# A change to a kernel

A Trainium2 kernel in Tile for eight cores. Each change is traced through the code before it is run; then its result is given, and at the end why.

## The inputs

From the reference program:

~~~python
kernel_name = 'mk_conv_seq_d1_conv_nchw256_124839'
_drawn_inputs = setup_float32
def setup_float32(seed: int = 0):
    np.random.seed(seed)
    _w = jnp.asarray
    def _rec_inputs():
        import jax
        import jax.numpy as jnp
        _gk = jax.random.key(0)
        x = 7.22e-05 + 1 * jax.random.normal(jax.random.fold_in(_gk, 1), (32, 256, 32, 32), jnp.float32)
        return x
    x = _rec_inputs()
    def _L0_conv_setup():
        import jax, jax.numpy as jnp
        import numpy as np
        EPS = 1e-05
        GROUPS = 8
        def group_norm(x, w, b):
            B, C, H, W = x.shape
            xg = x.reshape(B, GROUPS, C // GROUPS, H, W)
            mu = xg.mean(axis=(2, 3, 4), keepdims=True)
            var = xg.var(axis=(2, 3, 4), keepdims=True)
            xn = ((xg - mu) * jax.lax.rsqrt(var + EPS)).reshape(B, C, H, W)
            return xn * w[None, :, None, None] + b[None, :, None, None]
        key = jax.random.key(0)
        ks = jax.random.split(key, 6)
        B, C, H, W = (32, 256, 32, 32)
        x = jax.random.normal(ks[0], (B, C, H, W), dtype=jnp.float32)
        norm_w = jnp.ones((C,), dtype=jnp.float32)
        norm_b = jnp.zeros((C,), dtype=jnp.float32)
        qkv_w = jax.random.normal(ks[1], (3 * C, C), dtype=jnp.float32) * C ** (-0.5)
        proj_w = jax.random.normal(ks[2], (C, C), dtype=jnp.float32) * C ** (-0.5)
        proj_b = jnp.zeros((C,), dtype=jnp.float32)
        return {'x': x, 'norm_w': norm_w, 'norm_b': norm_b, 'qkv_w': qkv_w, 'proj_w': proj_w, 'proj_b': proj_b}
    _L0_conv_all = _L0_conv_setup()
    _L0_conv_in = {k: v for k, v in _L0_conv_all.items() if k in ('norm_w', 'norm_b', 'qkv_w', 'proj_w', 'proj_b', )}
    del _L0_conv_all
    return {
        "x": x,
        "L0_conv_norm_w": _L0_conv_in["norm_w"],
        "L0_conv_norm_b": _L0_conv_in["norm_b"],
        "L0_conv_qkv_w": _L0_conv_in["qkv_w"],
        "L0_conv_proj_w": _L0_conv_in["proj_w"],
        "L0_conv_proj_b": _L0_conv_in["proj_b"],
    }
def setup_float32(seed=0):
    import zlib
    import numpy as np
    out = dict(_drawn_inputs(seed))
    spreads = {'L0_conv_norm_w': (1.0, 0.2), 'L0_conv_norm_b': (0.0, 0.1), 'L0_conv_proj_b': (0.0, 0.1)}
    factors = {}
    for name, (base, spread) in spreads.items():
        noise = np.random.default_rng([zlib.crc32(name.encode()), seed]).standard_normal(out[name].shape)
        drawn = base * np.exp(spread * noise) if base else spread * noise
        out[name] = jnp.asarray(drawn.astype(out[name].dtype))
    for name, factor in factors.items():
        out[name] = (out[name] * factor).astype(out[name].dtype)
    return out
def setup_inputs():
    return {k: jnp.asarray(v).astype(jnp.bfloat16) for k, v in setup_float32(0).items()}
~~~

## The kernel

This version passes the check below.

~~~python
import concourse.bass as bass
import concourse.tile as tile
from concourse import mybir
from concourse.kernels.custom_comms.operand import get_peer_info
from concourse.kernels.custom_comms.mesh import tile_mesh_allgather_device
from concourse.libnrt import ArmIdentity
BF16 = mybir.dt.bfloat16
F32 = mybir.dt.float32
I32 = mybir.dt.int32
ALU = mybir.AluOpType
ACT = mybir.ActivationFunctionType
ENG = mybir.EngineType
AX = mybir.AxisListType
NCORES = 8
C = 256
N = 1024
NIMG = 4
NH = 2
HN = N // NH
CT = 2
MT = N // 128
NS = MT // 2
EPS = 1e-5
SPLIT = (4, 5, 6, 7, 8, 9)
Z_HI = 2.0 ** 60
Z_LO = 2.0 ** -60
def input_shard_spec():
    return {"x": (("core_a", "core_b", "hbm"), None, None, None)}
def _phys_of_logical():
    return {ArmIdentity(k, n=128).logical: ArmIdentity(k, n=128).pa for k in range(128)}
def kernel(tc, ins, outs):
    nc = tc.nc
    x, out = ins["x"], outs[0]
    xv = x.rearrange("b (t p) h w -> b p t (h w)", p=128)
    xd = x.rearrange("b (t p) h w -> b t p (h w)", p=128)
    ov = out.rearrange("b (t p) h w -> b p t (h w)", p=128)
    orv = out.rearrange("(r i) (t p) h w -> i t p r (h w)", p=128, i=NIMG)
    phys = _phys_of_logical()
    blocks = [(i, h, 0, HN) for i in range(NIMG - 1) for h in range(NH)]
    blocks += [(NIMG - 1, h, q0, HN // 2) for h in range(NH) for q0 in (0, HN // 2)]
    NB = len(blocks)
    chunks = [(b, 0, CT) for b in range(NB) if b not in SPLIT]
    chunks += [(b, c2, 1) for b in SPLIT for c2 in range(CT)]
    chunks.sort()
    chunk_of = {(b, c0 + cn - 1): k for k, (b, c0, cn) in enumerate(chunks)}
    with (
        tc.sbuf_pool(name="const", bufs=1) as const,
        tc.sbuf_pool(name="xs", bufs=NIMG) as xs,
        tc.sbuf_pool(name="work", bufs=2) as work,
        tc.sbuf_pool(name="small", bufs=2) as small,
        tc.psum_pool(name="ps_s", bufs=2) as ps_s,
        tc.psum_pool(name="ps_o", bufs=2) as ps_o,
        tc.psum_pool(name="ps_g", bufs=2) as ps_g,
    ):
        recv = const.tile([128, NCORES - 1, NIMG, NH, CT, HN], BF16, name="recv")
        every = const.tile([128, NCORES, 1], F32, name="every")
        bad = const.tile([128, 1], F32, name="bad")
        with (
            tc.collective(
                replica_groups=[list(range(NCORES))], shared_outs=[recv[:], every[:]],
                sems=len(chunks) + 2
            ) as cc,
            tc.manual_schedule(engines={ENG.PE, ENG.DVE, ENG.Activation, ENG.SP, ENG.Pool}),
        ):
            xt = [xs.tile([128, NH, CT, HN], BF16, name="xt") for _ in range(NIMG)]
            wqkv = const.tile([128, 6, C], BF16, name="wqkv")
            wqkv_v = ins["L0_conv_qkv_w"].rearrange("(t p) c -> p t c", p=128)
            wp = const.tile([128, CT, C], BF16, name="wp")
            vecs = const.tile([128, 3, CT], BF16, name="vecs")
            def load_x(eng, i, h):
                eng.dma_start(out=xt[i][:, h], in_=xv[i][:, :, h * HN:(h + 1) * HN])
            nc.scalar.preload_act_table_set("natural_log_exp_and_others")
            for h in range(NH):
                for ct in range(CT):
                    nc.sync.dma_start(out=xt[0][:, h, ct], in_=xv[0][:, ct, h * HN:(h + 1) * HN])
            nc.sync.dma_start(out=wqkv[:, 0:4, :], in_=wqkv_v[:, 0:4, :])
            for k, nm in enumerate(("L0_conv_norm_w", "L0_conv_norm_b", "L0_conv_proj_b")):
                nc.sync.dma_start(
                    out=vecs[:, k, :], in_=ins[nm].rearrange("(t p) -> p t", p=128))
            nc.sync.dma_start(
                out=wp[:], in_=ins["L0_conv_proj_w"].rearrange("(t p) c -> p t c", p=128))
            nc.sync.dma_start(out=wqkv[:, 4:6, :], in_=wqkv_v[:, 4:6, :])
            for i in range(1, NIMG):
                for h in range(NH):
                    load_x(nc.sync, i, h)
            ones = const.tile([128, 512], BF16, name="ones")
            nc.vector.memset(ones[:], 1.0)
            ident = const.tile([128, 128], BF16, name="ident")
            nc.gpsimd.memset(ident[:], 0.0)
            nc.gpsimd.affine_select(
                out=ident[:], in_=ident[:], compare_op=ALU.not_equal, fill=1.0, base=0,
                pattern=[[-1, 128]], channel_multiplier=1)
            gmat = const.tile([128, 128], F32, name="gmat")
            nc.vector.memset(gmat[:], 0.0)
            for g in range(4):
                nc.vector.memset(gmat[32 * g:32 * g + 32, 32 * g:32 * g + 32], 1.0 / 64.0)
            mhalf = const.tile([128, CT], F32, name="mhalf")
            nc.vector.memset(mhalf[:], -0.5)
            zlim = const.tile([128, 2], F32, name="zlim")
            nc.gpsimd.memset(zlim[:, 0:1], -Z_HI)
            nc.gpsimd.memset(zlim[:, 1:2], Z_LO)
            eps = const.tile([128, 1], F32, name="eps")
            nc.gpsimd.memset(eps[:], EPS)
            vecf = const.tile([128, 3, CT], F32, name="vecf")
            def warm(k):
                ps = ps_s.tile([128, 2, HN], F32, name="s")
                for _ in range(k):
                    nc.tensor.matmul(ps[:, 0, :], ones[:, :128], ones[:], start=True, stop=True)
            hs, gs, vs, norms = {}, {}, {}, {}
            def norm_stats(i, h, cts=range(CT)):
                if i not in norms:
                    norms[i] = {"st": small.tile([128, NH, CT, 6], F32, name="st"),
                                "mv": small.tile([128, NH, CT, 2], F32, name="mv")}
                for ct in cts:
                    nc.vector.bn_stats(norms[i]["st"][:, h, ct, :], xt[i][:, h, ct, :])
            def norm_stats_act(i, h, ct):
                mv = norms[i]["mv"]
                junk = small.tile([128, HN], BF16, name="junk")
                nc.scalar.activation(junk[:], xt[i][:, h, ct, :], ACT.Square, scale=HN ** -0.5,
                                     accum_out=mv[:, h, ct, 1:2])
                nc.scalar.activation(junk[:], xt[i][:, h, ct, :], ACT.Identity, scale=1.0 / HN,
                                     accum_out=mv[:, h, ct, 0:1])
            def norm_aggr(h, ct):
                nc.vector.bn_aggr(norms[0]["mv"][:, h, ct], norms[0]["st"][:, h, ct])
            def norm_second(h, ct):
                mv = norms[0]["mv"][:, h, ct]
                nc.vector.scalar_tensor_tensor(mv[:, 1:2], mv[:, 0:1], mv[:, 0:1], mv[:, 1:2],
                                               ALU.mult, ALU.add)
            def norm_pre(i, eng):
                st = norms[i]["st"][:].rearrange("p h t s -> p (h t) s")
                mv = norms[i]["mv"][:].rearrange("p h t s -> p (h t) s")
                for k in range(NH * CT):
                    nc.vector.bn_aggr(mv[:, k, :], st[:, k])
                sq = small.tile([128, NH * CT], F32, name="sq")
                eng.tensor_tensor(sq[:], mv[:, :, 0], mv[:, :, 0], ALU.mult)
                eng.tensor_tensor(mv[:, :, 1], mv[:, :, 1], sq[:], ALU.add)
                mv = norms[i]["mv"]
                eng.tensor_tensor(mv[:, 0], mv[:, 0], mv[:, 1], ALU.add)
            def norm_mm(i, halves=1):
                ps = ps_g.tile([128, CT, 2], F32, name="ps")
                for h in range(halves):
                    nc.tensor.matmul(ps[:].rearrange("p t s -> p (t s)"), gmat[:],
                                     norms[i]["mv"][:, h].rearrange("p t s -> p (t s)"),
                                     start=h == 0, stop=h == halves - 1)
                norms[i]["ps"] = ps
            def norm_post(i, eng):
                gm = small.tile([128, CT, 2], F32, name="gm")
                nc.scalar.copy(gm[:], norms[i]["ps"][:])
                var = small.tile([128, CT], F32, name="var")
                eng.tensor_tensor(var[:], gm[:, :, 0], gm[:, :, 0], ALU.mult)
                eng.tensor_tensor(var[:], gm[:, :, 1], var[:], ALU.subtract)
                eng.tensor_scalar(var[:], var[:], 0.0, EPS, ALU.max, ALU.add)
                rstd = small.tile([128, CT], F32, name="rstd")
                nc.gpsimd.tensor_tensor(rstd[:], var[:], mhalf[:], ALU.pow)
                ab = small.tile([128, 2, CT], F32, name="ab")
                eng.tensor_tensor(ab[:, 0], rstd[:], vecf[:, 0], ALU.mult)
                eng.tensor_tensor(ab[:, 1], gm[:, :, 0], ab[:, 0], ALU.mult)
                eng.tensor_tensor(ab[:, 1], vecf[:, 1], ab[:, 1], ALU.subtract)
                norms[i]["ab"] = ab
                hs[i] = work.tile([128, CT, N], BF16, name="h_sb")
            def norm_post_first():
                gp = norms[0]["ps"]
                var = small.tile([128, CT], F32, name="var")
                sq = small.tile([128, CT], F32, name="sqm")
                nc.scalar.activation(sq[:], gp[:, :, 0], ACT.Square)
                nc.vector.tensor_tensor(var[:], gp[:, :, 1], sq[:], ALU.subtract)
                nc.vector.tensor_scalar(var[:], var[:], 0.0, None, ALU.max)
                lnv = small.tile([128, CT], F32, name="lnv")
                nc.scalar.activation(lnv[:], var[:], ACT.Ln, bias=eps[:])
                rstd = small.tile([128, CT], F32, name="rstd")
                nc.scalar.activation(rstd[:], lnv[:], ACT.Exp, scale=-0.5)
                mw = small.tile([128, CT], F32, name="mw")
                nc.vector.scalar_tensor_tensor(mw[:], gp[:, :, 0], -1.0, vecf[:, 0], ALU.mult,
                                               ALU.mult)
                nc.vector.tensor_copy(msb[:].rearrange("p t c -> p (t c)"), mps[:])
                ab = small.tile([128, 2, CT], F32, name="ab")
                nc.vector.tensor_tensor(ab[:, 0], rstd[:], vecf[:, 0], ALU.mult)
                for ct in range(CT):
                    nc.vector.scalar_tensor_tensor(
                        ab[:, 1, ct:ct + 1], mw[:, ct:ct + 1], rstd[:, ct:ct + 1],
                        vecf[:, 1, ct:ct + 1], ALU.mult, ALU.add)
                norms[0]["ab"] = ab
                hs[0] = work.tile([128, CT, N], BF16, name="h_sb")
            def norm_apply(i, ct, halves, on_act=False):
                ab = norms[i]["ab"]
                h0, h1 = halves
                o = hs[i][:, ct, h0 * HN:h1 * HN].rearrange("p (h n) -> p h n", h=h1 - h0)
                if on_act:
                    nc.scalar.activation(o, xt[i][:, h0:h1, ct, :], ACT.Identity,
                                         scale=ab[:, 0, ct:ct + 1], bias=ab[:, 1, ct:ct + 1])
                else:
                    nc.vector.tensor_scalar(o, xt[i][:, h0:h1, ct, :], ab[:, 0, ct:ct + 1],
                                            ab[:, 1, ct:ct + 1], ALU.mult, ALU.add)
            def gproj(i, k, evac, spare=False):
                if k == 0:
                    gs[i] = work.tile([128, CT, N], BF16, name="g_sb")
                h, c2 = divmod(k, CT)
                ps = (ps_o.tile([128, 512], F32, name="po") if spare else
                      ps_g.tile([128, 512], F32, name="ps"))
                for ct in range(CT):
                    nc.tensor.matmul(ps[:], msb[:, ct, c2 * 128:(c2 + 1) * 128],
                                     hs[i][:, ct, h * HN:(h + 1) * HN],
                                     start=ct == 0, stop=ct == 1)
                evac(gs[i][:, c2, h * HN:(h + 1) * HN], ps[:])
            def vproj(i, k, evac):
                if k == 0:
                    vs[i] = work.tile([128, MT, C], BF16, name="v_sb")
                ps = ps_g.tile([128, 512], F32, name="ps")
                for q in range(2):
                    mt = 2 * k + q
                    for ct in range(CT):
                        nc.tensor.matmul(ps[:, q * C:(q + 1) * C],
                                         hs[i][:, ct, mt * 128:(mt + 1) * 128],
                                         wvp[:, ct, :], start=ct == 0, stop=ct == 1)
                evac(vs[i][:, 2 * k:2 * k + 2, :].rearrange("p m c -> p (m c)"), ps[:])
            pts, pss, rzs, pzs, pos = {}, {}, {}, {}, {}
            def cols(b):
                i, h, q0, w = blocks[b]
                return i, h, slice(q0, q0 + w), w, 1024 // w
            def wide(dt, k, w, size, name):
                t = work.tile([128, size], dt, name=name)
                return t[:, :k * w].rearrange("p (k w) -> p k w", w=w)
            def scores(b, j):
                i, h, qs, w, kt = cols(b)
                if j == 0:
                    pts[b] = wide(BF16, MT, w, MT * HN, "pt")
                pt = pts[b]
                ps = ps_s.tile([128, kt, w], F32, name="s")
                for k in range(kt):
                    mt = kt * j + k
                    for ct in range(CT):
                        nc.tensor.matmul(ps[:, k, :], hs[i][:, ct, mt * 128:(mt + 1) * 128],
                                         gs[i][:, ct, h * HN + qs.start:h * HN + qs.stop],
                                         start=ct == 0, stop=ct == 1)
                nc.scalar.activation(pt[:, kt * j:kt * (j + 1), :], ps[:], ACT.Exp,
                                     scale=C ** -0.5)
            def tree(b, kt):
                while kt > 1:
                    kt //= 2
                    w = cols(b)[3]
                    s1 = wide(BF16, kt, w, HN, "s1")
                    nc.vector.tensor_tensor(s1[:], pss[b][:, 0:kt], pss[b][:, kt:2 * kt], ALU.add)
                    pss[b] = s1
            def keysum(b, j):
                w, kt = cols(b)[3:]
                pt = pts[b]
                if j == 1:
                    pss[b] = wide(BF16, kt, w, N, "sm")
                    nc.vector.tensor_tensor(pss[b][:], pt[:, 0:kt], pt[:, kt:2 * kt], ALU.add)
                elif j > 1:
                    nc.vector.tensor_tensor(pss[b][:], pss[b][:], pt[:, kt * j:kt * (j + 1)],
                                            ALU.add)
                if kt * (j + 1) == MT:
                    tree(b, kt)
            zbad = const.tile([128, NB, 2], F32, name="zbad")
            def zcheck(b):
                pz = pzs[b]
                for k in range(2):
                    junk = small.tile([128, HN], BF16, name="zjunk")
                    nc.scalar.activation(junk[:, :pz.shape[-1]], pz[:], ACT.Relu,
                                         scale=1.0 - 2.0 * k, bias=zlim[:, k:k + 1],
                                         accum_out=zbad[:, b, k:k + 1])
            def zsum(b, more=(), check=True):
                w = cols(b)[3]
                pz = ps_g.tile([128, w], F32, name="ps")
                parts = [pss[b][:, 0], *more]
                for k, part in enumerate(parts):
                    nc.tensor.matmul(pz[:], ones[:, :128], part, start=k == 0,
                                     stop=k == len(parts) - 1)
                lz = wide(F32, 1, w, HN, "lz")[:, 0]
                nc.scalar.activation(lz, pz[:], ACT.Ln)
                rz = wide(F32, 1, w, HN, "rz")[:, 0]
                nc.scalar.activation(rz, lz, ACT.Exp, scale=-1.0)
                rzs[b] = rz
                pzs[b] = pz
                if check:
                    zcheck(b)
            def pv(b, c2, m0, m1):
                i, h, qs, w, kt = cols(b)
                if m0 == 0:
                    pos[b, c2] = ps_o.tile([128, w], F32, name="po")
                for mt in range(m0, m1):
                    nc.tensor.matmul(pos[b, c2][:], vs[i][:, mt, c2 * 128:(c2 + 1) * 128],
                                     pts[b][:, mt, :], start=mt == 0, stop=mt == MT - 1)
            def finish(b, c2, eng=nc.vector):
                i, h, qs, w, kt = cols(b)
                t = wide(F32, 1, w, HN, "t")[:, 0]
                nc.vector.tensor_tensor(t, pos[b, c2][:], rzs[b], ALU.mult)
                o = xt[i][:, h, c2, qs]
                if b < NB - 2:
                    eng.scalar_tensor_tensor(o, t, vecf[:, 2, c2:c2 + 1], o, ALU.add, ALU.add)
                else:
                    eng.tensor_tensor(o, t, xpb[:, c2, qs], ALU.add)
                if (b, c2) in chunk_of:
                    send(chunk_of[b, c2])
            sent = cc.sems[len(chunks) + 1]
            def sends_done():
                for arm in tc.SwitchCoreId([ENG.Pool], n=128):
                    rank = arm.logical % NCORES
                    if rank != 0:
                        p = get_peer_info(arm.pa, phys[arm.logical - rank])
                        cc.wait_inc(sent, len(chunks) * bin(p.peer_dma_mask).count("1"),
                                    acquire_for_writing=[t[:] for t in xt], block_collective=True)
            def send(k):
                b, c0, cn = chunks[k]
                i, h, qs, w, kt = cols(b)
                cs = slice(c0, c0 + cn)
                for arm in tc.SwitchCoreId([ENG.Pool, ENG.SP], n=128):
                    rank = arm.logical % NCORES
                    dst = phys[arm.logical - rank]
                    if rank != 0:
                        p = get_peer_info(arm.pa, dst)
                        cc.remote_dma(
                            recv[:, rank - 1, i, h, cs, qs], xt[i][:, h, cs, qs], remote_sem=cc.sems[k],
                            local_sem=sent, pid=p.peer_pid, routing_id=p.peer_routing_id,
                            dma_engine_mask=p.peer_dma_mask)
                    else:
                        inc = sum(
                            bin(get_peer_info(phys[arm.logical + r], dst).peer_dma_mask).count("1")
                            for r in range(1, NCORES))
                        if k == 0:
                            cc.wait_entry_barrier(synchronizes=[])
                        ohs = slice(h * HN + qs.start, h * HN + qs.stop)
                        if b < NB - 2:
                            nc.sync.dma_start(out=ov[i][:, cs, ohs], in_=xt[i][:, h, cs, qs])
                        cc.wait_inc(cc.sems[k], inc, acquire=[recv[:, :, i, h, cs, qs]])
                        for c2 in range(c0, c0 + cn):
                            nc.sync.dma_start(out=orv[i, c2][:, 1:, ohs],
                                              in_=recv[:, :, i, h, c2, qs])
            act_evac = nc.scalar.copy
            dve_evac = nc.vector.tensor_copy
            warm(9)
            norm_stats(0, 0, (0,))
            norm_stats_act(0, 0, 1)
            norm_aggr(0, 0)
            norm_stats(0, 1, (0,))
            norm_second(0, 0)
            norm_stats(0, 1, (1,))
            norm_aggr(1, 0)
            norm_aggr(1, 1)
            norm_second(1, 0)
            norm_second(1, 1)
            norm_mm(0, NH)
            msb = const.tile([128, CT, C], BF16, name="msb")
            mps = ps_o.tile([128, 512], F32, name="po")
            for ct in range(CT):
                for ot in range(CT):
                    nc.tensor.matmul(mps[:, ct * C:(ct + 1) * C],
                                     wqkv[:, ot, ct * 128:(ct + 1) * 128],
                                     wqkv[:, 2 + ot, :], start=ot == 0, stop=ot == 1)
            nc.vector.tensor_copy(vecf[:], vecs[:])
            norm_post_first()
            wpt = const.tile([128, CT, C], BF16, name="wpt")
            pt_ = ps_g.tile([128, 1024], BF16, name="ps")
            for ot in range(CT):
                for c2 in range(CT):
                    nc.tensor.transpose(pt_[:, (2 * ot + c2) * 128:(2 * ot + c2 + 1) * 128],
                                        wp[:, c2, ot * 128:(ot + 1) * 128], ident[:])
            nc.scalar.copy(wpt[:].rearrange("p t c -> p (t c)"), pt_[:, :512])
            warm(5)
            norm_apply(0, 0, (0, 1))
            norm_apply(0, 1, (0, 1))
            norm_apply(0, 0, (1, 2), on_act=True)
            norm_apply(0, 1, (1, 2))
            for k in range(2):
                gproj(0, k, act_evac if k % 2 else dve_evac)
            wvp = const.tile([128, CT, C], BF16, name="wvp")
            ps = ps_o.tile([128, 512], F32, name="po")
            for ct in range(CT):
                for ot in range(CT):
                    nc.tensor.matmul(ps[:, ct * C:(ct + 1) * C],
                                     wqkv[:, 4 + ot, ct * 128:(ct + 1) * 128],
                                     wpt[:, ot, :], start=ot == 0, stop=ot == 1)
            nc.scalar.copy(wvp[:].rearrange("p t c -> p (t c)"), ps[:])
            for k in range(2, 4):
                gproj(0, k, act_evac if k % 2 else dve_evac, spare=k > 2)
            xpb = const.tile([128, CT, HN], F32, name="xpb")
            for c2 in range(CT):
                nc.gpsimd.tensor_scalar(xpb[:, c2], xt[NIMG - 1][:, NH - 1, c2],
                                        vecf[:, 2, c2:c2 + 1], None, ALU.add)
            for b in range(NB - 1):
                i, h, qs, w, kt = cols(b)
                ns = MT // kt
                nxt = i + 1
                first = h == 0 and qs.start == 0
                for j in range(ns):
                    scores(b, j)
                    if first and nxt < NIMG and j == (2 if b == 0 else 0):
                        norm_mm(nxt)
                        norm_post(nxt, nc.gpsimd)
                    s0, s1 = 4 * j // ns, 4 * (j + 1) // ns
                    for s in range(s0, s1):
                        if first:
                            vproj(i, s, act_evac)
                        elif nxt < NIMG:
                            for k in ((), (0,), (1,), (2, 3))[s] if b == 1 else (s,):
                                gproj(nxt, k, act_evac)
                        if b > 0:
                            c2, q = divmod(s, 2)
                            late = blocks[b - 1][3] < HN
                            if s == 1 and not late:
                                zsum(b - 1)
                            pv(b - 1, c2, q * 4, (q + 1) * 4)
                            if s == 1 and late:
                                zsum(b - 1)
                            if s == 1:
                                finish(b - 1, 0)
                    if first and nxt < NIMG:
                        if b == 0 and j < NH:
                            norm_stats(nxt, j)
                        if b == 0 and j == 1:
                            norm_pre(nxt, nc.gpsimd)
                        if j == 3 or b > 0 and j == 2:
                            for ct in range(CT) if b == 0 else (j - 2,):
                                norm_apply(nxt, ct, (0, NH))
                    elif not first and nxt + 1 < NIMG:
                        if j < NH:
                            norm_stats(nxt + 1, j)
                        elif j == NH:
                            norm_pre(nxt + 1, nc.gpsimd)
                    keysum(b, j)
                if b > 0:
                    finish(b - 1, 1)
            a, b = NB - 2, NB - 1
            half = MT // 2
            scores(b, 0)
            pv(a, 0, 0, MT)
            zsum(a, check=False)
            pss[b] = pts[b][:, :half]
            tree(b, half)
            finish(a, 0)
            scores(b, 1)
            zcheck(a)
            pv(a, 1, 0, MT)
            late = wide(BF16, half // 2, HN // 2, N, "sm")
            nc.vector.tensor_tensor(late, pts[b][:, half:half + half // 2],
                                    pts[b][:, half + half // 2:], ALU.add)
            finish(a, 1)
            pv(b, 0, 0, half)
            zsum(b, [late[:, m] for m in range(half // 2)], check=False)
            pv(b, 0, half, MT)
            finish(b, 0)
            zcheck(b)
            pv(b, 1, 0, MT)
            finish(b, 1)
            for b in (a, b):
                i, h, qs, w, kt = cols(b)
                ohs = slice(h * HN + qs.start, h * HN + qs.stop)
                for c2 in range(CT):
                    nc.scalar.dma_start(out=ov[i][:, c2, ohs], in_=xt[i][:, h, c2, qs])
            nc.vector.tensor_reduce(bad[:], zbad[:], AX.XY, ALU.max)
            cc.remote_dma_broadcast_einops(
                every[:], bad[:], remote_sem=cc.sems[len(chunks)], repeat="R p f -> S p R f")
            sends_done()
            cc.wait_inc(cc.sems[len(chunks)], 16, acquire=[every[:]])
            flag = const.tile([128, 2], F32, name="flag")
            nc.vector.tensor_reduce(flag[:, 0:1], every[:], AX.XY, ALU.max)
            flagi = const.tile([128, 1], I32, name="flagi")
            nc.vector.tensor_scalar(flagi[:], flag[:, 0:1], 0.0, None, ALU.is_gt)
        redo = nc.values_load(flagi[0:1, 0:1], min_val=0, max_val=1,
                              skip_runtime_bounds_check_because="the result of a comparison")
        with tc.If(redo, preferred_fallthrough_block=False):
            flat = recv[:].rearrange("p a b c d e -> p (a b c d e)")
            n = NH * CT * HN
            with tc.For_i(0, NIMG) as img:
                i = 0
                norms.clear()
                xf = xs.tile([128, CT, N], BF16, name="xt")
                xt[i] = xf[:].rearrange("p c (h n) -> p h c n", h=NH)
                for ct in range(CT):
                    nc.gpsimd.dma_start(
                        out=xf[:, ct],
                        in_=xd[bass.ds(img, 1), ct].rearrange("b p n -> p (b n)"))
                for h in range(NH):
                    norm_stats(i, h)
                norm_pre(i, nc.vector)
                norm_mm(i)
                norm_post(i, nc.vector)
                for ct in range(CT):
                    norm_apply(i, ct, (0, NH))
                for k in range(4):
                    gproj(i, k, dve_evac)
                    vproj(i, k, act_evac)
                with tc.For_i(0, N, 128) as q0:
                    qs = bass.ds(q0, 128)
                    ps = ps_s.tile([128, 2, HN], F32, name="s")
                    for k in range(2):
                        for ct in range(CT):
                            nc.tensor.matmul(ps[:, k, :], gs[i][:, ct, qs],
                                             hs[i][:, ct, k * HN:(k + 1) * HN],
                                             start=ct == 0, stop=ct == 1)
                    mx = small.tile([128, 4], F32, name="mx")
                    nc.vector.tensor_reduce(mx[:, 0:1], ps[:], AX.XY, ALU.max)
                    nc.vector.tensor_scalar(mx[:, 1:2], mx[:, 0:1], -(C ** -0.5), None, ALU.mult)
                    p_sb = work.tile([128, N], BF16, name="sm")
                    nc.scalar.activation(p_sb[:], ps[:].rearrange("p k q -> p (k q)"), ACT.Exp,
                                         scale=C ** -0.5, bias=mx[:, 1:2], accum_out=mx[:, 2:3])
                    nc.vector.reciprocal(mx[:, 3:4], mx[:, 2:3])
                    nc.vector.tensor_scalar(p_sb[:], p_sb[:], mx[:, 3:4], None, ALU.mult)
                    pt_ = ps_g.tile([128, N], BF16, name="ps")
                    for mt in range(MT):
                        nc.tensor.transpose(pt_[:, mt * 128:(mt + 1) * 128],
                                            p_sb[:, mt * 128:(mt + 1) * 128], ident[:])
                    pt = wide(BF16, MT, 128, MT * HN, "pt")
                    nc.scalar.copy(pt.rearrange("p m q -> p (m q)"), pt_[:])
                    po = ps_o.tile([128, CT, 128], F32, name="po")
                    for c2 in range(CT):
                        for mt in range(MT):
                            nc.tensor.matmul(po[:, c2], vs[i][:, mt, c2 * 128:(c2 + 1) * 128],
                                             pt[:, mt, :], start=mt == 0, stop=mt == MT - 1)
                        nc.vector.scalar_tensor_tensor(
                            xf[:, c2, qs], po[:, c2], vecf[:, 2, c2:c2 + 1], xf[:, c2, qs],
                            ALU.add, ALU.add)
                nc.gpsimd.tensor_copy(flat[:, bass.ds(img * n, n)],
                                      xf[:].rearrange("p c n -> p (c n)"))
            for i in range(NIMG):
                a = NIMG * n + (i % 3) * NCORES * n
                got = flat[:, a:a + NCORES * n].rearrange("p (r f) -> p r f", r=NCORES)
                tile_mesh_allgather_device(
                    tc, got, flat[:, i * n:(i + 1) * n], "R p f -> S p R f",
                    replica_groups=[list(range(NCORES))])
                got = got.rearrange("p r (c n) -> p r c n", c=CT)
                for c2 in range(CT):
                    nc.gpsimd.dma_start(out=orv[i, c2], in_=got[:, :, c2])
~~~

## The check

Each version is built for the chip and then run in the instruction-level simulator with its race detector on. The run must end, and the outputs must be finite and agree with the reference within bounds. A version can fail by a data race, a semaphore race, a deadlock, NaN or inf, wrong values, a read of memory that it has not written, or a refusal by the build. The simulator fills memory that was never written with NaN and refuses most reads of bytes that still belong to an earlier tile. Tile gives a tile its slot at its first write; tiles of one tag take their slots in the order in which the code first writes them, while other ready work may be reordered; a deadlock over slots is found when the kernel is built.

## Change 1, to the kernel above

~~~diff
--- before.py
+++ after.py
@@ -234,16 +234,25 @@
                                          start=ct == 0, stop=ct == 1)
                 nc.scalar.activation(pt[:, kt * j:kt * (j + 1), :], ps[:], ACT.Exp,
                                      scale=C ** -0.5)
-            def tree(b, kt):
+            def tree(b, kt, name="s1"):
                 while kt > 1:
                     kt //= 2
                     w = cols(b)[3]
-                    s1 = wide(BF16, kt, w, HN, "s1")
+                    s1 = wide(BF16, kt, w, HN, name)
                     nc.vector.tensor_tensor(s1[:], pss[b][:, 0:kt], pss[b][:, kt:2 * kt], ALU.add)
                     pss[b] = s1
             def keysum(b, j):
                 w, kt = cols(b)[3:]
                 pt = pts[b]
+                if kt == NS:
+                    first = pss.get(b)
+                    pss[b] = pt[:, kt * j:kt * (j + 1)]
+                    tree(b, kt, "s0" if j == 0 else "s1")
+                    if j == 1:
+                        both = wide(BF16, 1, w, w, "s2")
+                        nc.vector.tensor_tensor(both, first[:], pss[b][:], ALU.add)
+                        pss[b] = both
+                    return
                 if j == 1:
                     pss[b] = wide(BF16, kt, w, N, "sm")
                     nc.vector.tensor_tensor(pss[b][:], pt[:, 0:kt], pt[:, kt:2 * kt], ALU.add)
@@ -293,6 +302,10 @@
                     eng.tensor_tensor(o, t, xpb[:, c2, qs], ALU.add)
                 if (b, c2) in chunk_of:
                     send(chunk_of[b, c2])
+            def own_store(b, c2):
+                i, h, qs, w, kt = cols(b)
+                nc.scalar.dma_start(out=ov[i][:, c2, h * HN + qs.start:h * HN + qs.stop],
+                                    in_=xt[i][:, h, c2, qs])
             sent = cc.sems[len(chunks) + 1]
             def sends_done():
                 for arm in tc.SwitchCoreId([ENG.Pool], n=128):
@@ -426,10 +439,10 @@
             scores(b, 0)
             pv(a, 0, 0, MT)
             zsum(a, check=False)
-            pss[b] = pts[b][:, :half]
-            tree(b, half)
             finish(a, 0)
+            keysum(b, 0)
             scores(b, 1)
+            own_store(a, 0)
             zcheck(a)
             pv(a, 1, 0, MT)
             late = wide(BF16, half // 2, HN // 2, N, "sm")
@@ -438,16 +451,14 @@
             finish(a, 1)
             pv(b, 0, 0, half)
             zsum(b, [late[:, m] for m in range(half // 2)], check=False)
+            own_store(a, 1)
             pv(b, 0, half, MT)
             finish(b, 0)
             zcheck(b)
+            own_store(b, 0)
             pv(b, 1, 0, MT)
             finish(b, 1)
-            for b in (a, b):
-                i, h, qs, w, kt = cols(b)
-                ohs = slice(h * HN + qs.start, h * HN + qs.stop)
-                for c2 in range(CT):
-                    nc.scalar.dma_start(out=ov[i][:, c2, ohs], in_=xt[i][:, h, c2, qs])
+            own_store(b, 1)
             nc.vector.tensor_reduce(bad[:], zbad[:], AX.XY, ALU.max)
             cc.remote_dma_broadcast_einops(
                 every[:], bad[:], remote_sem=cc.sems[len(chunks)], repeat="R p f -> S p R f")
~~~

### Trace

1. Hunks in order.
 - `tree` gains a tag argument, default `"s1"`.
 - `keysum` gets a branch for `kt == NS` using tag `s1` and the new `s0` and `s2` of pool `work` (2 slots each).
 - `own_store` is new: one ACT-queue DMA per (block, c2) from `xt` to `ov`.
 - In the tail, `keysum(b, 0)` replaces the slice plus `tree(b, half)` and now follows `finish(a, 0)`.
 - The last loop of four ACT stores is removed. Its four stores are spread over the tail. No semaphore count and no PSUM tag is edited.

2. Which blocks take the branch? MT = 8, so NS = 4. `kt = 1024 // w` is 2 for w = 512 (blocks 0 to 5) and 4 for w = 256 (blocks 6 to 9), with NB = 10. The loop `for b in range(NB - 1)` calls `keysum` for 6, 7, 8 with j = 0 and 1. Block 9 gets only `keysum(b, 0)` in the tail. Blocks 0 to 5 keep the old path. The local `first` in `keysum` hides the loop's own `first` only inside that function, and it is read only at j == 1.

3. Block 6, j = 0. `pss.get(6)` is None. `pss[6] = pt[:, 0:4]`, written by the Exp of `scores(6, 0)`. `tree(6, 4, "s0")` makes A = [128,2,256] from pt 0:2 + 2:4, then B = [128,1,256] from A[0] + A[1]. At j = 1 `first` is B and `pss[6] = pt[:, 4:8]`. The tree makes C and D in `s1`, and `both` = B + D in `s2`, with shape [128,1,256]. `zsum` reads `pss[b][:, 0]`, which is [128,256] and matches `pz`. All eight key tiles are counted once, in three bf16 add levels as before. The values agree in kind with the old sum.

4. Could B be overwritten before `both` reads it? `s0` has two slots and gets two tiles per block. Between B and `both` no other `s0` tile is written. Block 7's A takes the slot of A, whose last reader made B. Block 7's B takes the slot of B, whose reader is `both` of block 6. All of these are DVE instructions in written order, so a slot wait points backwards. Closed by `tree(b, kt, "s0" if j == 0 else "s1")`.

5. `s1` at the change of width: block 5's last `s1` tile is read on PE by `zsum(5)`, written in the trip b = 6, j = 0, s == 1. The first new `s1` tile of block 6 comes in `keysum(6, 1)`, after it. `s2`: block 8's tile takes block 6's slot, whose reader `zsum(6)` stands in trip b = 7. No wait points forward.

6. Block 9: `keysum(b, 0)` leaves B of block 9 in `pss[9]`, the sum of pt 0:4. `late` is [128,2,256], the sum of pt 4:6 and 6:8. `zsum(b, [late[:, m] ...])` adds three matmuls in one group, covering all eight tiles. Calling `keysum(9, 1)` would have counted twice, but it is not called. `half` is still defined for `late` and the `pv` calls.

7. Is the moved tree late enough for a PE or slot cycle? DVE order is now finish(8,0), tree of 9, `late`, finish(8,1). finish(8,0) needs `pv(8,0)` and `rz`, both before it on PE and ACT. `zsum(9)` on PE needs tree and `late`, neither of which needs anything later on PE. pos(9,0) takes the `po` slot of pos(8,0), freed by finish(8,0). pos(9,1) takes that of pos(8,1), freed by finish(8,1) before `zsum(9)` results are used. `ps_g`: `zsum(9)` takes the slot other than that of `zsum(8)`, so `zcheck(8)` still finds its `pz`. This closes.

8. ACT stream: Exp 9/0, Ln and Exp of 8, Exp 9/1, store(8,0), `zcheck(8)`, Ln and Exp of 9, store(8,1), `zcheck(9)`, store(9,0), store(9,1). Could a store hold ACT against something it must feed? store(8,0) waits for finish(8,0), which needs only the earlier `rz(8)`. store(8,1) waits for finish(8,1), which needs `pv(8,1)`: PE reaches that after `scores(9, 1)`, whose `s` tile needs only earlier Exps. store(9,0) waits for finish(9,0), needing `rz(9)`, already earlier on ACT, and `pv(9,0)`. Each wait points backwards.

9. Are the stores ordered after the finishing write? Each `own_store(b, c2)` is written after `finish(b, c2)`, and Tile adds the DVE to DMA wait from `in_=xt[i][:, h, c2, qs]`. The later finishes write other (c2, qs) ranges: store(8,0) reads c2 = 0, q 0:256; finish(8,1) writes c2 = 1; finish(9,0) writes q 256:512. `send` only reads the same bytes. In `ov` each store has its own rows and columns; the gathered stores use `orv[...][:, 1:]`. For blocks 8 and 9 `send` issues no own store because `b < NB - 2` is false, so nothing is stored twice. The Trainium skill's DMA page says two DMAs are ordered only by a completion semaphore; here no two touch the same bytes. The removed loop carried no data wait of its own except those on the finishes.

10. Space, bytes per partition, with 32-byte padding.
 - const: recv 114688, wqkv 3072, wp 1024, ones 1024, ident 256, gmat 512, msb, wpt and wvp 3072, xpb 4096, small ones 384. Total 128128.
 - xs: 4 × 4096 = 16384.
 - work before: 2 × (h, g, v 12288 + pt 8192 + s1 1024 + sm, lz, rz, t 8192) = 59392.
 - small: 2 × (st 96 + mv 32 + junk and zjunk 2048 + nine of 32) = 4928.
 - Before 208832. Added 2 × (1024 + 512) = 3072, giving 211904.

 The Trainium skill's SBUF page gives 224 KiB less 16 KiB of scratch, about 208 KiB. That leaves about 900 bytes. Whether the collective helpers reserve SBUF of their own is not printed; the printed allocations fit.

11. Operand legality: the new adds are bf16 SBUF on DVE, all starting at partition 0, so no differing quadrants. `wide(BF16, 1, w, w, "s2")` slices 256 of 256 columns. The ACT stores are plain copies without cast.

12. Weighing: no slot cycle, unwritten read or lost key tile was found. The riskiest new access is `first[:]` in `both`, closed by the separate `s0` tag with two tiles per block. The remaining doubt is the margin of about 900 bytes. The version is expected to pass.

Verdict before the run: it passes the check (chance of passing: 84 in 100).

### Result

The version passed the check.

## Why change 1 passed

A near version deadlocked:

~~~text
concourse.bass_interp.DeadlockException: Deadlock detected!
Tile s1_2129 (needed by I-2130, InstTensorTensor from kernel.py::242) is waiting for a slot of tag 's1' (without tag= or offset=, a tile's tag is its name) of pool 'work' (bufs=2); all of that tag's slots are held by s1_2094, s1_2127.
If the tiles on a line above must be live at the same time, raise bufs= for their tag or give some of them another tag.
Core 0, ins I-2132, InstTensorTensor from kernel.py::253 deadlocked waiting for instruction I-2130, InstTensorTensor from kernel.py::242 to complete in instruction I-2132
[cut]
~~~

From that version to this one:

~~~diff
--- before.py
+++ after.py
@@ -235,9 +235,9 @@
                 nc.scalar.activation(pt[:, kt * j:kt * (j + 1), :], ps[:], ACT.Exp,
                                      scale=C ** -0.5)
-            def tree(b, kt):
+            def tree(b, kt, name="s1"):
                 while kt > 1:
                     kt //= 2
                     w = cols(b)[3]
-                    s1 = wide(BF16, kt, w, HN, "s1")
+                    s1 = wide(BF16, kt, w, HN, name)
                     nc.vector.tensor_tensor(s1[:], pss[b][:, 0:kt], pss[b][:, kt:2 * kt], ALU.add)
                     pss[b] = s1
@@ -248,7 +248,7 @@
                     first = pss.get(b)
                     pss[b] = pt[:, kt * j:kt * (j + 1)]
-                    tree(b, kt)
+                    tree(b, kt, "s0" if j == 0 else "s1")
                     if j == 1:
-                        both = wide(BF16, 1, w, HN, "s2")
+                        both = wide(BF16, 1, w, w, "s2")
                         nc.vector.tensor_tensor(both, first[:], pss[b][:], ALU.add)
                         pss[b] = both
~~~

The easiest break is in the new `keysum` branch. For a block with `kt == NS` at j = 1, three sums must be live at once: `first` from j = 0, the first-level sum of `pt[:, 4:8]`, and the second-level sum made from it. `first` is held until the add into `both`, which also reads the second-level sum.

The line that keeps this right is `tree(b, kt, "s0" if j == 0 else "s1")`: `first` sits in `s0`, and the j = 1 pair fills the two `s1` slots. The slots of `s0` and `s1` are reused only after DVE reads already passed, or, for the `s1` tiles of blocks 0 to 5, after the `zsum` of that block on PE, which is written earlier.

The near version called `tree(b, kt)` with `s1` for all. Its message fits: `s1_2129` is the second-level sum, needed by I-2130. `s1_2094` is likely `first` and `s1_2127` the first-level sum that I-2130 reads. I-2132, the add into `both`, waits for I-2130, yet only it releases `first`. The block is likely 6, the first to take the branch. The deciding rule, stated in the message, is that tiles live together need as many slots as there are of them. The narrower `s2` has no part in the deadlock; it saves 1024 bytes, more than the margin of about 900, so beside the new `s0` the space sum needs it.

On a chip. No chip run of this version is shown, and a pass in the simulator leaves that open.

The trace in hindsight. The forecast was right. Step 4 decided it: it asked whether `first` survives until `both` and closed that with the `"s0" if j == 0 else "s1"` line, though it did not count the three tiles that would be live under one tag. Recounted, the space sum holds: 128128 + 16384 + 59392 + 4928 = 208832, and 3072 added gives 211904, which is about 900 bytes under about 212,800. The ACT order of step 8 and the matmul count of step 6 hold too. Step 9 is too broad where it says that no two DMAs touch the same bytes: the redo's stores to `orv[i, c2]` take all rows, so they write the bytes of the own stores again, later in the code and under Tile's write ordering. Step 10 left open whether the collective helpers reserve SBUF; the passing build settles that the kernel fits.

To carry over. When a reduction tree is split so that an early partial result must outlive a second tree, count the tiles of that tag live at the second tree's last write against `bufs`, including the input and the output of that write.
